# A change to a kernel

A Trainium2 kernel in raw Bass. Each change is traced through the code before it is run; then its result is given, and at the end why.

## The inputs

From the reference program:

~~~python
kernel_name = 'mk_decoder_preln_d1_seqx_r4_e86fe8'
~~~

The reference program's inputs, by name, type and shape:

~~~text
x: float32 [16, 256, 512]
fside_S2_0: float32 [256]
ctx_2048: float32 [16, 256, 512]
L0_attn_w_qkv: float32 [1536, 512]
L0_attn_w_proj: float32 [512, 512]
L0_xattn_k: float32 [32, 512]
L0_ffn_gate_w: float32 [512, 1536]
L0_ffn_up_w: float32 [512, 1536]
L0_ffn_down_w: float32 [1536, 512]
L0_ffn_gate_scale: float32 [1536]
L0_ffn_up_scale: float32 [1536]
L0_ffn_down_scale: float32 [512]
~~~

## The kernel

This version passes the check below. Parts that the changes do not touch are left out, as marked.

~~~python
from contextlib import ExitStack
import concourse.bass as bass
from concourse import mybir
F32 = mybir.dt.float32
F16 = mybir.dt.float16
BF16 = mybir.dt.bfloat16
I32 = mybir.dt.int32
ALU = mybir.AluOpType
ACT = mybir.ActivationFunctionType
AXIS = mybir.AxisListType
P = 128
RMAX = bass.bass_isa.ReduceOp.max
EPS = 1e-5
ROUND = 1.5 * 2.0 ** 23
# ... lines 15 to 21 left out
    def wait_ge(self, sem, value):
        if value > self.seen.get(sem, 0):
            self.eng.wait_ge(sem, value)
            self.seen[sem] = value
class Chain:
    def __init__(self, waits, sem):
        self.waits, self.sem, self.n = waits, sem, 0
# ... lines 29 to 33 left out
class Banks:
    def __init__(self, tiles):
        self.tiles, self.n, self.freed, self.of = tiles, 0, [None] * len(tiles), {}
    def take(self, key, waits, released_by):
        i = self.n % len(self.tiles)
        self.n += 1
        if self.freed[i] is not None:
            waits.wait_ge(*self.freed[i])
        self.freed[i] = released_by
        self.of[key] = self.tiles[i]
        return self.tiles[i]
def decoder_kernel(nc, x, skip, ctx_in, w_qkv, w_proj, k_turned, w_gate, w_up, w_down,
                   gate_scale, up_scale, down_scale, x1_dram, wq8_dram, out):
    V, S, G, T, Y = nc.vector, nc.scalar, nc.gpsimd, nc.tensor, nc.sync
    B, N, C = x.shape
    HEADS, D = 16, C // 16
    CB = C // P
    NT = N // P
# ... lines 52 to 59 left out
    GQ = C // P
# ... lines 61 to 65 left out
    NX, NPACK, NP = 8, 3, 3
    HIGH_ON_ACT = (1, 2, 3, 4, 5, 6, 7)
    with ExitStack() as ctx:
# ... lines 69 to 72 left out
        def signal(name):
            return ctx.enter_context(nc.semaphore(name))
        def signals(name, n):
            return [signal(f"{name}{i}") for i in range(n)]
# ... lines 77 to 94 left out
        misc_tiles = [pb(ctx, f"misc{i}", [P, 512], F32) for i in range(2)]
        part1 = ctx.enter_context(ExitStack())
        q = lambda *a: sb(part1, *a)
        misc1 = Banks(misc_tiles + [pb(part1, "misc2", [P, 512], F32)])
        wprojT = q("wprojT", [P, CB, C], BF16)
        x_sb = [q(f"x_sb{i}", [P, NT, C], F32) for i in range(NX)]
        oqT = q("oqT", [P, CB, N], BF16)
        wqkvT = q("wqkvT", [P, CB, 3 * C], BF16)
        qkt = [q(f"qkt{i}", [P, 2, N], F32) for i in range(3)]
# ... lines 104 to 109 stand in the diff
        mask_qk = q("mask_qk", [P, 2, P], BF16)
        mask_kq = q("mask_kq", [P, 4, P], BF16)
        pick = q("pick", [P, H_HEADS, P], BF16)
        with ExitStack() as prep:
            wraw = [sb(prep, f"wraw{i}", [P, WB, C], F32) for i in range(4)]
            tern = [sb(prep, f"tern{i}", [P, WB, C], BF16) for i in range(2)]
            wsums = sb(prep, "wsums", [P, 4], F32)
            rows_s = sb(prep, "rows_s", [2 * IB, P], F32)
        packs.append(q("pack2", [P, 2, R, GQ, N], F16))
        oraw = [q(f"oraw{i}", [P, NT, HEADS, VW + D], F32) for i in range(2)]
# ... lines 120 to 125 stand in the diff
        negmax = [q(f"negmax{i}", [P, NT, 32], F32) for i in range(2)]
        nmT = [q(f"nmT{i}", [P, N], BF16) for i in range(2)]
        pT = [q(f"pT{i}", [P, 6, P], F32) for i in range(3)]
        pH = [q(f"pH{i}", [P, 6, P], F16) for i in range(3)]
        pL = [q(f"pL{i}", [P, 6, P], F16) for i in range(2)]
        s_qk = pb(part1, "s_qk", [P, 8, P], F32)
        s_kq = pb(part1, "s_kq", [P, 8, P], F32)
        pv = pb(part1, "pv", [P, 512], F32)
        part1.close()
# ... lines 135 to 138 left out
        L = C
# ... lines 140 to 150 left out
        wd = q("wd", [P, IB, C], F16)
        down_bc = q("down_bc", [P, C], F32)
# ... lines 153 to 156 left out
        x_grp = [q(f"x_grp{i}", [P, GROUP, C], F32) for i in range(3)]
# ... lines 158 to 170 left out
        fn = [q(f"fn{i}", [P, C], F32) for i in range(2)]
        fnh = q("fnh", [P, GROUP, C], F16)
        fnl = q("fnl", [P, GROUP, C], F16)
# ... lines 174 to 177 left out
        fuL = [q(f"fuL{i}", [P, GN], F16) for i in range(IB - 4)]
        with ExitStack() as down_prep:
            d_raw = [sb(down_prep, f"d_raw{i}", [P, C], F32) for i in range(2)]
            d_pow = [sb(down_prep, f"d_pow{i}", [P, C], F32) for i in range(2)]
        fuL += [q(f"fuL{i}", [P, GN], F16) for i in range(IB - 4, IB)]
        yo = [q(f"yo{i}", [P, C], F32) for i in range(2)]
        x1_head = x1_dram.rearrange("(b h i) c -> h b i c", h=M_HEADS, i=M_POS)
        out_head = out.rearrange("b (h i) c -> h b i c", h=M_HEADS)
        ctx_head = ctx_in.rearrange("b (h i) c -> h b i c", h=M_HEADS)
# ... lines 187 to 198 stand in the diff
        wround_done, tern_done, wtr_pe = signal("wround"), signal("tern"), signal("wtr_pe")
        wT_act, wT_dve = signal("wT_act"), signal("wT_dve")
        tab_pe, tab_done = signal("tab_pe"), signal("tab")
        qk_pe, qk_scaled, qk_high, qk_low = signal("qk_pe"), signal("qk_scaled"), signal("qk_high"), signal("qk_low")
        packed = signals("packed", NPACK)
        v_pe, v_high, v_low = signal("v_pe"), signal("v_high"), signal("v_low")
        s_pe, max_done = signal("s_pe"), signal("max")
        negmax_done, mT_pe, mT_high, mT_low = signal("negmax"), signal("mT_pe"), signal("mT_high"), signal("mT_low")
        st_pe, exp_done = signal("st_pe"), signal("exp")
# ... lines 208 to 210 left out
        o_sum, o_round, c2_done = signal("o_sum"), signal("o_round"), signal("c2")
        oqT_pe, oqT_done = signal("oqT_pe"), signal("oqT")
        proj_pe, x1_done = signal("proj_pe"), signal("x1")
        fw_in, fw_stored = signals("fw_in", 2), signal("fw_stored")
        fw_mask, fw_pow_done, fw_scaled, fw_added, fw_taken = (signal("fw_mask"), signal("fw_pow"), signal("fw_scaled"),
                                                               signal("fw_added"), signal("fw_taken"))
        m_xin, m_cin, m_tin = signals("m_xin", GROUP), signal("m_cin"), signal("m_tin")
        m_xrows = signals("m_xrows", 2)
# ... lines 219 to 226 left out
        d_in = signals("d_in", 2)
# ... lines 228 to 230 left out
                                                   signal("f_n"), signal("f_nh"), signal("f_nl"))
        f_turned = signal("f_turned")
        f_tr, f_T, f_gu, f_silu, f_fuse = signal("f_tr"), signal("f_T"), signal("f_gu"), signal("f_silu"), signal("f_fuse")
        f_fh, f_fl, f_down, f_y, f_out = signal("f_fh"), signal("f_fl"), signal("f_down"), signal("f_y"), signal("f_out")
        f_stored = signals("f_stored", 2)
        PROB = HP + 4
        EXP, HIGH, LOW, WEIGH, WEIGHED = (PROB + i for i in (1, 2, 3, 4, 5))
        FINISH = WEIGHED + PAIRS
        LOAD_AHEAD = 3
# ... lines 240 to 251 stand in the diff
        def batches(t, begin, steps, first=0):
            for b in range(first, B):
                k = t - begin - b * PAIRS
                if 0 <= k < steps:
                    yield b, k
        def project_steps(t):
            for b, k in batches(t, PROJECT_AT, PAIRS + 9):
                if b > 0 or k >= PAIRS:
# ... lines 260 to 270 left out
        wq8 = wq8_dram.rearrange("m n p c -> m (n p c)").rearrange("m (n p c) -> m n p c", p=P, c=PIECE)
        def high_done(n):
            b, p = divmod(n, PAIRS)
            if p in HIGH_ON_ACT:
                return high_act, b * len(HIGH_ON_ACT) + HIGH_ON_ACT.index(p) + 1
            other = [i for i in range(PAIRS) if i not in HIGH_ON_ACT]
            return high_dve, b * len(other) + other.index(p) + 1
        def wT_ready(w, i):
# ... lines 279 to 285 stand in the diff
            w.wait_ge(qk_low, 4 * B)
            w.wait_ge(v_pe, 2 * B)
            for b in range(B - NPACK, B):
                w.wait_ge(packed[b % NPACK], 16 * 4 * R * (b // NPACK + 1))
        def scored(w):
            projected(w)
            w.wait_ge(s_pe, B * PAIRS)
            w.wait_ge(st_pe, B * PAIRS)
        def x1_stored_but_two(w):
            for b in range(B - NX, B - 2):
                w.wait_ge(x1_out[b % NX], 16 * (b // NX + 1))
        def x1_stored(w, t):
            x1_stored_but_two(w)
            w.wait_ge(x1_last[t], 32)
# ... lines 300 to 315 left out
        DOWN_END = [2 * IB + DOWN_ORDER.index((t, 1)) for t in range(GROUP)]
# ... lines 317 to 350 left out
        def tensor_program(tensor):
            w = Waits(tensor)
            def turn_weights(i):
                for ob in range(WB):
                    freed = (wT_act, 2 * i + ob // 2 + 1) if ob % 2 == 0 else (wT_dve, 2 * i + ob // 2 + 1)
                    w.wait_ge(const_done, C_BASE)
                    bank = misc1.take(("wT", i, ob), w, freed)[:].bitcast(BF16)
# ... lines 358 to 361 left out
            def weight_total(pieces, use):
                n = len(pieces)
                bank = misc1.take(("wtot", use), w, (wscale_done, use + 1))
# ... lines 365 to 367 left out
            def spread_c(b):
                bank = misc1.take(("cbc", b), w, (cbc_done, b + 1))
# ... lines 370 to 374 left out
            def turn_xq(b, j):
                w.wait_ge(xround_done, NT * (b + 1))
                bank = misc1.take(("xqT", b, j), w, (xqT_done, 2 * b + j + 1))
                for i in range(2):
                    cb = 2 * j + i
                    for t in range(NT):
                        made = T.transpose(bank[:, i * N + t * P:i * N + (t + 1) * P], xn[:, t, cb * P:(cb + 1) * P], ident[:])
                made.then_inc(xqT_pe, 1)
# ... lines 383 to 389 stand in the diff
                    for cb in range(CB):
                        made = T.matmul(bank[:, g * N:(g + 1) * N], wqkvT[:, cb, o0:o0 + P], xqT[b % 3][:, cb, :],
                                        start=cb == 0, stop=cb == CB - 1)
# ... lines 393 to 399 stand in the diff
                                    start=cb == 0, stop=cb == CB - 1)
                made.then_inc(v_pe, 1)
            def row_max(n):
                b, p = divmod(n, PAIRS)
                pack = packs[b % NPACK]
                w.wait_ge(const_done, C_PART1)
                w.wait_ge(max_done, n)
                w.wait_ge(packed[b % NPACK], 16 * 4 * R * (b // NPACK + 1))
# ... lines 408 to 415 left out
            def turn_max(use):
                bank = misc1.take(("mT", use), w, (mT_low, use + 1))
# ... lines 418 to 442 left out
            def weigh(n):
# ... lines 444 to 450 left out
                w.wait_ge(const_done, C_ONCE)
                w.wait_ge(pv_out, n)
                for t in range(NT):
                    for hh in range(2):
                        for mt in range(t + 1):
                            block, h = 2 * hh + t if mt == t else 4 + hh, 2 * p + hh
                            T.matmul(acc[:, t, hh, :], ph[:, block, :], v[:, mt, h, :], start=mt == 0, stop=False)
                            made = T.matmul(acc[:, t, hh, :], pl[:, block, :], v[:, mt, h, :], start=False, stop=mt == t)
# ... lines 459 to 471 stand in the diff
                                    start=cb == 0, stop=cb == CB - 1)
                made.then_inc(proj_pe, 1)
            def turn_c(h, banks):
                bank = banks.take(("cT", h), w, (m_cT, h + 1))
                w.wait_ge(m_cin, 16 * (h + 1))
                for lb in range(LB):
                    made = T.transpose(bank[:, lb * P:(lb + 1) * P], c_sb[:, lb * P:(lb + 1) * P], ident[:])
                made.then_inc(m_ctr, 1)
# ... lines 480 to 482 left out
            for j in range(2):
                turn_xq(0, j)
# ... lines 485 to 491 left out
            for j in range(2):
                turn_xq(1, j)
            bank = misc1.take("tab", w, (tab_done, 1))
            w.wait_ge(rows_in, 32)
            T.transpose(bank[:, 0:2 * IB], rows_s[:], ident[0:2 * IB, 0:2 * IB]).then_inc(tab_pe, 1)
            for t in STEPS:
                if (n := pair(t, WEIGH)) is not None:
                    weigh(n)
                if (n := pair(t, 0)) is not None:
                    row_max(n)
                if (n := pair(t, PROB)) is not None:
# ... lines 503 to 510 stand in the diff
                        if k in NEXT_TURN_AT:
                            turn_oq(b, NEXT_TURN_AT.index(k))
                        if k == NEXT_OUT_AT:
                            project_out(b, 0)
                    elif k == 0:
                        turn_oq(b, 0)
                        project_out(b, 0)
                        project_out(b - 1, 1)
                        turn_oq(b, 1)
                        project_out(b, 1)
                for b, k in project_steps(t):
                    if k < 4:
                        multiply_qk(b, k)
# ... lines 524 to 532 stand in the diff
                    if k == 1:
                        turn_max(use)
                if t == PREFETCHED_AT:
                    turn_c(0, misc1)
            misc2.freed[:] = misc1.freed[:2]
            w.wait_ge(*misc1.freed[2])
            w.wait_ge(max_done, B * PAIRS)
            def turn_v(h):
                bank = misc2.take(("vT", h), w, (m_vT, h + 1))
# ... lines 542 to 563 left out
            def mix(h, s):
# ... lines 565 to 569 left out
                elif n >= 6:
# ... lines 571 to 574 left out
                elif lb == 0:
                    made = T.matmul(to, tap(h, 0), keys_values(h, 0, half), start=True, stop=True)
                elif lb == 2:
                    w.wait_ge(m_own, 2 * (h - SHARED_FROM) + 1)
                    made = T.matmul(to, toep_own[:, 0, :], keys_values(h, 1, half), start=True, stop=True)
                elif lb == 1:
# ... lines 581 to 586 left out
            def turn_back(h):
                bank = misc2.take(("o", h), w, (m_x2, h + 1))
# ... lines 589 to 592 left out
            def turn_fn(gi, cb):
                bank = misc2.take(("fT", gi, cb), w, (f_T, cb + 1))
# ... lines 595 to 601 left out
            def gate_up(gi, ib, which):
# ... lines 603 to 608 left out
                bank = gu.take(("gu", gi, ib, which), w, freed)
# ... lines 610 to 614 left out
            def down(gi, t, second):
                w.wait_ge(d_taken, IB)
                n = IB * (gi + 1) if second else IB * gi + IB // 2 + 1
                if not second:
                    gu.take(("down", gi, t), w, (f_y, GROUP * gi + t + 1))
# ... lines 620 to 645 left out
                    if u < 2 * IB:
                        gate_up(gi, u // 2, u % 2)
                    else:
                        t, second = DOWN_ORDER[u - 2 * IB]
                        down(gi, t, second == 1)
                if h < M_HEADS - 1:
                    prepare(h + 1, s)
        def vector_program(vector):
            w = Waits(vector)
# ... lines 655 to 661 stand in the diff
                for t in range(NT):
                    chain.wait()
                    chain.step(V.bn_stats(stats[:, t, :], xs[:, t, :]))
                    chain.wait()
                    made = V.bn_aggr(sm[:, 2 * t:2 * t + 2], stats[:, t, :])
                    if t < NT - 1:
                        chain.step(made)
                made.then_inc(stats_done, 1)
            def max_in(b):
# ... lines 671 to 673 left out
                V.tensor_reduce(out=sm[:, 8:10], in_=xn[:], op=ALU.max, axis=AXIS.X, apply_absolute_value=True).then_inc(xmax_done, 1)
# ... lines 675 to 682 left out
            def weight_scale(n, at, use):
                w.wait_ge(wtot_pe, use + 1)
                bank = misc1.of["wtot", use]
                chain.step(V.tensor_reduce(out=ws[:, at:at + 1], in_=bank[:, 0:n], op=ALU.add, axis=AXIS.X))
                chain.wait()
                chain.step(V.tensor_scalar(ws[:, at:at + 1], ws[:, at:at + 1], 1.0 / (n * C * C), EPS, ALU.mult, ALU.max))
                chain.wait()
                V.reciprocal(ws[:, at + 1:at + 2], ws[:, at:at + 1]).then_inc(wscale_done, 1)
            def ternary(i):
                w.wait_ge(wround_done, i + 1)
                chain.step(V.tensor_scalar(wraw[i][:], wraw[i][:], ROUND - 1.0, ROUND + 1.0, ALU.max, ALU.min))
# ... lines 694 to 696 left out
                V.tensor_scalar(tern[i % 2][:], wraw[i][:], ROUND, None, ALU.subtract).then_inc(tern_done, 1)
                dst, o_first = (wqkvT, i * C) if i < 3 else (wprojT, 0)
                for ob in range(1, WB, 2):
                    w.wait_ge(wtr_pe, WB * i + ob + 1)
                    src = misc1.of["wT", i, ob][:].bitcast(BF16)[:, 0:CB * P].rearrange("p (c o) -> p c o", c=CB)
                    V.tensor_copy(dst[:, :, o_first + ob * P:o_first + (ob + 1) * P], src).then_inc(wT_dve, 1)
            def scale_qk(b, g2):
# ... lines 704 to 708 left out
                bank = misc1.of["qk", b, g2]
                V.tensor_tensor(qkt[n % 3][:], bank[:].rearrange("p (g n) -> p g n", g=2),
                                cbc[b % 2][:].unsqueeze(1).broadcast_to([P, 2, N]), ALU.mult).then_inc(qk_scaled, 1)
            def split_v(b, t):
                n, bank = 2 * b + t, misc1.of["v", b, t]
                w.wait_ge(v_pe, n + 1)
# ... lines 715 to 740 left out
            def low_max(use):
                nt, bank = nmT[use % 2], misc1.of["mT", use]
# ... lines 743 to 749 left out
            def finish(b, k):
                osmall = osmalls[b % 2]
                am, step, inv, c2 = (osmall[:, NT * j:NT * (j + 1)] for j in range(4))
                rl = osmall[:, 4 * NT:4 * NT + NT * HEADS].rearrange("p (t h) -> p t h", t=NT)
                if k == 0:
                    w.wait_ge(pv_out, PAIRS * (b + 1))
                    raw = oraw[b % 2]
                    V.reciprocal(rl, raw[:, :, :, D])
                    chain.step(V.tensor_tensor(raw[:, 0, :, 0:D], raw[:, 0, :, 0:D], raw[:, 0, :, VW:VW + D], ALU.add))
                elif k == 1:
# ... lines 760 to 766 stand in the diff
                    w.wait_ge(o_mult, b + 1)
                    if b >= 2:
                        w.wait_ge(ostep_done, b - 1)
                    V.tensor_reduce(out=am, in_=o_sb[:], op=ALU.max, axis=AXIS.X, apply_absolute_value=True).then_inc(omax_done, 1)
                elif k == 3:
                    w.wait_ge(ostep_done, b + 1)
                    V.reciprocal(inv, step).then_inc(oscale_done, 1)
                for t in range(NT):
                    if k == X1_AT[t] and b < B - 2:
                        w.wait_ge(c2_done, b + 1)
                        add_out(b, t)
            def add_out(b, t):
                xs, c2 = x_sb[b % NX], osmalls[b % 2][:, NT * 3:NT * 4]
                w.wait_ge(proj_pe, out_count(b, t))
                V.scalar_tensor_tensor(out=xs[:, t, :], in0=misc1.of["proj", b, t][:], scalar=c2[:, t:t + 1],
                                       in1=xs[:, t, :], op0=ALU.mult, op1=ALU.add).then_inc(x1_done, 1)
            def finish_last():
                b = B - 1
                osmall, raw = osmalls[b % 2], oraw[b % 2]
                am, step, inv, c2 = (osmall[:, NT * j:NT * (j + 1)] for j in range(4))
                rl = osmall[:, 4 * NT:4 * NT + NT * HEADS].rearrange("p (t h) -> p t h", t=NT)
                w.wait_ge(pv_out, PAIRS * B)
# ... lines 789 to 795 stand in the diff
                        w.wait_ge(o_sum, B)
                    V.tensor_tensor(o_sb[:, t, 0:C].rearrange("p (h d) -> p h d", d=D), raw[:, t, :, 0:D],
                                    rl[:, t, :].unsqueeze(2).broadcast_to([P, HEADS, D]), ALU.mult).then_inc(o_mult, 1)
                    w.wait_ge(o_mult, b + t + 1)
                    V.tensor_reduce(out=am[:, t:t + 1], in_=o_sb[:, t, :], op=ALU.max, axis=AXIS.X,
                                    apply_absolute_value=True).then_inc(omax_done, 1)
                    if t == 0:
                        w.wait_ge(ostep_done, b + 1)
# ... lines 804 to 855 left out
            chain.step(V.tensor_scalar(o_sb[:, :, C], ones[:, 0:NT], ws[:, 1:2], EPS, ALU.mult, ALU.mult))
            w.wait_ge(tab_pe, 1)
            V.tensor_copy(cols[:], misc1.of["tab"][:, 0:2 * IB]).then_inc(tab_done, 1)
            for t in STEPS:
# ... lines 860 to 866 left out
                for b, k in batches(t, FINISH, 14):
                    if b < B - 1:
                        finish(b, k)
                    elif k == 0:
                        finish_last()
                for b, k in project_steps(t):
                    if 1 <= k < 5:
                        scale_qk(b, k - 1)
                    if k in V_SPLIT_AT:
                        split_v(b, V_SPLIT_AT.index(k))
                for b, k in batches(t, NORM_AT, LOAD_AHEAD + 11, 2):
                    if k == LOAD_AHEAD:
                        stats_in(b)
                    elif k == LOAD_AHEAD + 4:
                        max_in(b)
                    elif k == LOAD_AHEAD + 5:
# ... lines 883 to 893 left out
            def prepare(h, k):
# ... lines 895 to 907 left out
                elif k == 1:
# ... lines 909 to 965 left out
            def norm(gi, k):
# ... lines 967 to 981 left out
                elif k == 2:
# ... lines 983 to 985 left out
            def unit(gi, u):
                if 2 <= u <= 2 * IB and u % 2 == 0:
                    fuse(gi, u // 2 - 1)
                if u - 1 in DOWN_END:
                    t = DOWN_END.index(u - 1)
# ... lines 991 to 1004 left out
            def fuse_bound():
# ... lines 1006 to 1008 left out
                chain.step(V.scalar_tensor_tensor(out=bound[:, 0:1], in0=bound[:, 0:1], scalar=4.0 * C * C, in1=bound[:, 1:2],
# ... lines 1010 to 1052 left out
        def scalar_program(scalar):
            w = Waits(scalar)
            def moments(b):
                sm = small[b % 4]
                w.wait_ge(stats_done, b + 1)
                S.activation(sm[:, 4:6], sm[:, 1:2 * NT:2], ACT.Copy, bias=EPS)
                S.activation(sm[:, 14:16], sm[:, 0:2 * NT:2], ACT.Copy, scale=-1.0).then_inc(var_done, 1)
            def step_in(b):
                sm = small[b % 4]
                w.wait_ge(xmax_done, b + 1)
                S.activation(sm[:, 12:14], sm[:, 8:10], ACT.Copy, scale=1.0 / 127.0).then_inc(c_done, 1)
            def normalise(b):
# ... lines 1065 to 1071 stand in the diff
            def round_in(b, t):
                sm = small[b % 4]
                w.wait_ge(xn_done, b + 1)
# ... lines 1075 to 1080 stand in the diff
                w.wait_ge(const_done, C_BASE)
                if b > 0:
                    w.wait_ge(cbc_pe, b)
                for t in range(NT):
                    made = S.activation(diag[:, t, :], ident[:], ACT.Copy, scale=sm[:, 12 + t:13 + t])
                made.then_inc(diag_done, 1)
            def copy_c(b):
                w.wait_ge(cbc_pe, b + 1)
                if b >= 2:
                    w.wait_ge(qk_scaled, 4 * (b - 1))
                S.activation(cbc[b % 2][:], misc1.of["cbc", b][:, 0:N], ACT.Copy).then_inc(cbc_done, 1)
            def copy_xqT(b, j):
                w.wait_ge(xqT_pe, 2 * b + j + 1)
                if b >= 3:
                    w.wait_ge(v_pe, 2 * (b - 2))
                src = misc1.of["xqT", b, j][:].rearrange("p (c n) -> p c n", c=2)
                S.activation(xqT[b % 3][:, 2 * j:2 * j + 2, :], src, ACT.Copy, bias=-ROUND).then_inc(xqT_done, 1)
            def round_weights(i):
# ... lines 1099 to 1101 left out
                S.activation(wraw[i][:], wraw[i][:], ACT.Copy, bias=ROUND, scale=ws[:, 2 * use + 1:2 * use + 2]).then_inc(wround_done, 1)
            def copy_weights(i):
                dst, o_first = (wqkvT, i * C) if i < 3 else (wprojT, 0)
                for ob in range(0, WB, 2):
                    w.wait_ge(wtr_pe, WB * i + ob + 1)
                    src = misc1.of["wT", i, ob][:].bitcast(BF16)[:, 0:CB * P].rearrange("p (c o) -> p c o", c=CB)
                    S.activation(dst[:, :, o_first + ob * P:o_first + (ob + 1) * P], src, ACT.Copy).then_inc(wT_act, 1)
            def high_qk(b, g2):
# ... lines 1110 to 1113 left out
                S.activation(qkhl[b % 2][:, qk, 0, g0:g0 + 2, :], qkt[n % 3][:], ACT.Copy).then_inc(qk_high, 1)
            def high_max(use):
# ... lines 1116 to 1119 left out
                S.activation(nmT[use % 2][0:32, :], misc1.of["mT", use][0:32, 0:N], ACT.Copy).then_inc(mT_high, 1)
            def exponentials(n):
# ... lines 1122 to 1125 left out
                S.activation(pT[n % NP][:], s_kq[:, 0:6, :], ACT.Exp, scale=ws[:, 4:5]).then_inc(exp_done, 1)
            def high_part(n):
# ... lines 1128 to 1130 left out
                S.activation(pH[n % NP][:], pT[n % NP][:], ACT.Copy).then_inc(high_act, 1)
            def weighed(n):
# ... lines 1133 to 1137 left out
                S.activation(oraw[b % 2][:, :, 2 * p:2 * p + 2, :], acc, ACT.Copy).then_inc(pv_out, 1)
            def finish(b, k):
                osmall = osmalls[b % 2]
                am, step, inv, c2 = (osmall[:, NT * j:NT * (j + 1)] for j in range(4))
                if k == 3:
                    w.wait_ge(omax_done, b + 1)
                    if b >= 2:
                        w.wait_ge(c2_done, b - 1)
                    S.activation(step, am, ACT.Copy, scale=1.0 / 127.0).then_inc(ostep_done, 1)
                for t in range(NT):
                    if k == OUT_ROUND_AT[t]:
                        w.wait_ge(oscale_done, b + 1)
                        S.activation(o_sb[:, t, 0:C], o_sb[:, t, 0:C], ACT.Copy, bias=ROUND, scale=inv[:, t:t + 1]).then_inc(o_round, 1)
                if k == OUT_ROUND_AT[1]:
                    if b >= 2:
# ... lines 1153 to 1165 stand in the diff
                b = B - 1
                osmall = osmalls[b % 2]
                am, step, inv, c2 = (osmall[:, NT * j:NT * (j + 1)] for j in range(4))
                w.wait_ge(c2_done, b - 1)
                w.wait_ge(x1_done, out_count(b - 2, 1))
                for t in range(NT):
                    w.wait_ge(omax_done, b + t + 1)
                    S.activation(step[:, t:t + 1], am[:, t:t + 1], ACT.Copy, scale=1.0 / 127.0).then_inc(ostep_done, 1)
                    w.wait_ge(oscale_done, b + t + 1)
                    S.activation(o_sb[:, t, 0:C], o_sb[:, t, 0:C], ACT.Copy, bias=ROUND, scale=inv[:, t:t + 1]).then_inc(o_round, 1)
                    if t == 0:
                        w.wait_ge(ostep_done, b + 1)
                    else:
                        copy_oqT(b, 0)
                        w.wait_ge(ostep_done, b + 2)
                    S.activation(c2[:, t:t + 1], step[:, t:t + 1], ACT.Copy, scale=ws[:, 5:6]).then_inc(c2_done, 1)
                copy_oqT(b, 1)
            def scale_piece(n):
                w.wait_ge(fw_pow_done, n + 1)
                S.activation(fw_pow[n % 2][:], fw_pow[n % 2][:], ACT.Copy, scale=FP8_STEP).then_inc(fw_scaled, 1)
            def turn_taps(h):
# ... lines 1187 to 1189 left out
                S.activation(toep[h % 2][:], hankel[:, ::-1], ACT.Copy).then_inc(m_toep, 1)
            def copy_cT(h, banks):
# ... lines 1192 to 1195 left out
                S.activation(cT[h % 2][:].rearrange("p a b -> p (a b)"), banks.of["cT", h][:], ACT.Copy).then_inc(m_cT, 1)
            S.dma_start(rows_s[0:IB, :], gate_scale.rearrange("(b p) -> b p", p=P)).then_inc(rows_in, 16)
            S.dma_start(rows_s[IB:2 * IB, :], up_scale.rearrange("(b p) -> b p", p=P)).then_inc(rows_in, 16)
            S.dma_start(skips[:].rearrange("p h i -> p (h i)"), skip.rearrange("(o n) -> o n", o=1).broadcast_to([P, N])).then_inc(skips_in, 16)
# ... lines 1200 to 1209 left out
            for j in range(2):
                copy_xqT(0, j)
# ... lines 1212 to 1225 left out
            for j in range(2):
                copy_xqT(1, j)
            for t in STEPS:
# ... lines 1229 to 1234 left out
                for b, k in batches(t, FINISH, 14):
                    if b < B - 1:
                        finish(b, k)
                    elif k == 0:
# ... lines 1239 to 1242 left out
                for b, k in batches(t, NORM_AT, LOAD_AHEAD + 11, 2):
                    if k == LOAD_AHEAD + 1:
                        moments(b)
                    if k == LOAD_AHEAD + 3:
                        normalise(b)
                    if k == LOAD_AHEAD + 5:
                        step_in(b)
                    for i in range(NT):
                        if k == LOAD_AHEAD + X_ROUND_AT[i]:
# ... lines 1252 to 1260 stand in the diff
                    if k == 2:
                        high_max(use)
                if (n := piece(t, FACTOR_AT)) is not None:
                    scale_piece(n)
                if t == PREFETCHED_AT:
                    projected(w)
                    turn_taps(0)
                    copy_cT(0, misc1)
            scored(w)
            def prepare(h, k):
                if k == 0 and h > 0:
                    turn_taps(h)
                elif k == 2:
# ... lines 1274 to 1276 left out
                    S.activation(v_sb[:], xs, ACT.Identity, bias=sm[:, 9:10], scale=sm[:, 8:9]).then_inc(m_v, 1)
                    if h > 0:
                        copy_cT(h, misc2)
                elif k == 3:
# ... lines 1281 to 1284 left out
                    S.activation(vT[:].rearrange("p a b -> p (a b)"), misc2.of["vT", h][:], ACT.Copy).then_inc(m_vT, 1)
            def copy_shared(h, s):
# ... lines 1287 to 1289 left out
                S.activation(shared[s][:], shared_bank[:], ACT.Copy).then_inc(m_shc, 1)
            def silu(gi, ib):
# ... lines 1292 to 1296 left out
                S.activation(sil[n % 2][:], gu.of["gu", gi, ib, 0][:], ACT.Silu, scale=gs[:, ib:ib + 1]).then_inc(f_silu, 1)
            def high_fu(gi, ib):
# ... lines 1299 to 1302 left out
                S.activation(fuH[:, ib, :], fu[n % 2][:], ACT.Copy).then_inc(f_fh, 1)
            def norm(gi, k):
                sm = fstat[gi % 2]
                rstd, shift = sm[:, 6 + 2 * GROUP:6 + 3 * GROUP], sm[:, 6 + 3 * GROUP:6 + 4 * GROUP]
                if k in (2, 3):
                    for t in (2 * (k - 2), 2 * (k - 2) + 1):
# ... lines 1309 to 1312 left out
                        S.activation(fn[n % 2][:], x_grp[gi % 3][:, t, :], ACT.Identity, bias=shift[:, t:t + 1],
# ... lines 1314 to 1317 left out
                        S.activation(fnh[:, t, :], fn[n % 2][:], ACT.Copy).then_inc(f_nh, 1)
                elif k in (5, 6) and gi == GROUPS - 1:
                    for cb in (2 * (k - 5), 2 * (k - 5) + 1):
# ... lines 1321 to 1324 left out
                        S.activation(fT[:, cb, :, :], src, ACT.Copy).then_inc(f_T, 1)
# ... lines 1326 to 1346 left out
        def gpsimd_program(gpsimd):
# ... lines 1348 to 1355 left out
            G.memset(xn[:, :, C], EPS).then_inc(const_done, 1)
# ... lines 1357 to 1416 left out
            for t in STEPS:
# ... lines 1418 to 1424 left out
                for b, k in batches(t, NORM_AT, LOAD_AHEAD + 11, 2):
                    if k == LOAD_AHEAD + 2:
# ... lines 1427 to 1505 left out
            def norm(gi, k):
# ... lines 1507 to 1510 left out
                elif k in (3, 4):
# ... lines 1512 to 1517 left out
            def unit(gi, u):
# ... lines 1519 to 1522 left out
                if u - 2 in DOWN_END:
                    t = DOWN_END.index(u - 2)
# ... lines 1525 to 1543 left out
                    unit(gi, u)
                for gi, k in groups(g, GROUP_NORM_AT, NORM_STEPS):
                    norm(gi, k)
                if h < M_HEADS - 1:
                    prepare(h + 1, s)
                if (ib := down_block(g, 1)) is not None:
                    down_weights(ib)
        def sync_program(sync):
            w = Waits(sync)
# ... lines 1553 to 1559 stand in the diff
                w.wait_ge(qk_high, 4 * (b + 1))
                w.wait_ge(qk_low, 4 * (b + 1))
                if b >= NPACK:
                    w.wait_ge(st_pe, PAIRS * (b - NPACK + 1))
                for r in range(R):
                    for j in range(4):
# ... lines 1566 to 1571 stand in the diff
            def store_x1(b):
                w.wait_ge(x1_done, 2 * (b + 1))
                Y.dma_start(x1_dram[b * N:(b + 1) * N, :].rearrange("(t p) c -> p t c", p=P),
                            x_sb[b % NX][:]).then_inc(x1_out[b % NX], 16)
            def load_piece(n):
                if n >= PIECES:
                    return
                m, at = divmod(n, PIECES // 2)
                cb, o = divmod(at, INNER // PIECE)
# ... lines 1581 to 1583 left out
                Y.dma_start(fw_raw[n % 2][:], (w_gate, w_up)[m][cb * P:(cb + 1) * P, o * PIECE:(o + 1) * PIECE]).then_inc(fw_in[n % 2], 16)
            def store_piece(n):
                m, at = divmod(n, PIECES // 2)
                w.wait_ge(fw_taken, n + 1)
                Y.dma_start(wq8[m, at], fw_out[:]).then_inc(fw_stored, 16)
            def load_ctx(h):
                w.wait_ge(m_ctr, h)
                Y.dma_start(c_sb[:], ctx_head[h]).then_inc(m_cin, 16)
            def load_taps(h):
                w.wait_ge(m_toep, h)
                turned = bass.AP(tensor=k_turned.tensor, offset=h * k_turned.shape[1], ap=[[1, P], [1, L]])
                Y.dma_start(hankel[:], turned).then_inc(m_tin, 16)
            load_x(0)
            qkv_view = w_qkv.rearrange("(g t p) c -> g p t c", p=P, t=WB)
            for i in range(3):
                Y.dma_start(wraw[i][:], qkv_view[i]).then_inc(wraw_in[i], 16)
            load_x(1)
            Y.dma_start(wraw[3][:], w_proj.rearrange("(g t p) c -> g p t c", p=P, t=WB)[0]).then_inc(wraw_in[3], 16)
            for t in range(NORM_AT + 2 * PAIRS, PROJECT_AT):
                for b, k in batches(t, NORM_AT, LOAD_AHEAD + 11, 2):
                    if k == 0:
                        load_x(b)
# ... lines 1606 to 1617 stand in the diff
                    load_piece(0)
                    load_piece(1)
                if (n := piece(t, STORE_AT)) is not None:
                    store_piece(n)
                    load_piece(n + 2)
                if t == PREFETCH_AT:
                    projected(w)
                    load_ctx(0)
                    load_taps(0)
            def load_first(h):
                x1_stored_but_two(w)
                Y.dma_start(x_grp[0][0:(B - 2) * M_POS, h, :], x1_head[h, 0:B - 2]).then_inc(m_xin[h], 16)
            def load_rows(b, h):
                w.wait_ge(x1_done, out_count(b, 0))
                Y.dma_start(x_grp[0][b * M_POS:(b + 1) * M_POS, h, :],
                            x_sb[b % NX][h * M_POS:(h + 1) * M_POS, 0, :]).then_inc(m_xrows[h], 16)
            def load_x1(h):
# ... lines 1635 to 1638 left out
                Y.dma_start(x_grp[gi % 3][:, h % GROUP, :], x1_head[h]).then_inc(m_xin[h % GROUP], 16)
# ... lines 1640 to 1643 left out
            def gate_up_load(k):
                m, cb = divmod(k, CB)
                n = INNER // PIECE
                Y.dma_start((wg, wu)[m][:, cb, :].rearrange("p (n c) -> p n c", c=PIECE),
                            wq8[m, cb * n:(cb + 1) * n].rearrange("n p c -> p n c")).then_inc(gate_up_in, 16)
            def down_load(ib):
                if ib >= 2:
                    w.wait_ge(d_taken, ib - 1)
                Y.dma_start(d_raw[ib % 2][:], w_down[ib * P:(ib + 1) * P, :]).then_inc(d_in[ib % 2], 16)
            def turn_fn(gi, t):
# ... lines 1654 to 1656 left out
                for part, src in ((0, fnh), (1, fnl)):
                    Y.dma_start(fT[:, :, part, t * P:(t + 1) * P], src[:, t, :], transpose=True).then_inc(f_turned, 16)
            def store_out(gi, t):
                n = GROUP * gi + t
                w.wait_ge(f_out, n + 1)
                Y.dma_start(out_head[n], yo[n % 2][:]).then_inc(f_stored[n % 2], 16)
# ... lines 1663 to 1673 left out
            Y.dma_start(down_bc[:], down_scale.rearrange("(o c) -> o c", o=1).broadcast_to([P, C])).then_inc(down_in, 16)
            for g in range(ALL_STEPS):
# ... lines 1676 to 1689 left out
                for gi, u in groups(g, UNIT_AT, UNIT_STEPS):
                    if u - 3 in DOWN_END:
                        store_out(gi, DOWN_END.index(u - 3))
# ... lines 1693 to 1702 left out
def kernel(**inputs):
# ... lines 1704 to 1716 left out
    x1 = nc.dram_tensor("x1_scratch", (b * n, c), F32, kind="Internal").ap()
# ... lines 1718 to 1722 left out
~~~

## The check

Each version is built for the chip and then run in the instruction-level simulator with its race detector on. The run must end, and the outputs must be finite and agree with the reference within bounds. A version can fail by a data race, a semaphore race, a deadlock, NaN or inf, wrong values, a read of memory that it has not written, or a refusal by the build. The simulator fills memory that was never written with NaN and refuses most reads of bytes that still belong to an earlier tile.

## Change 1, to the kernel above

~~~diff
--- before.py
+++ after.py
@@ -104,6 +104,7 @@
         qkhl = [q(f"qkhl{i}", [P, 2, 2, GQ, N], F16) for i in range(2)]
         xn = q("xn", [P, NT, C + 1], F32)
         xqT = [q(f"xqT{i}", [P, CB, N], BF16) for i in range(3)]
+        xq16 = q("xq16", [P, NT, C], BF16)
         diag = q("diag", [P, NT, P], F32)
         cbc = [q(f"cbc{i}", [P, N], F32) for i in range(2)]
         packs = [q(f"pack{i}", [P, 2, R, GQ, N], F16) for i in range(2)]
@@ -120,6 +121,7 @@
         fw_raw = [q(f"fw_raw{i}", [P, PIECE], F32) for i in range(2)]
         fw_pow = [q(f"fw_pow{i}", [P, PIECE], F32) for i in range(2)]
         o_sb = q("o_sb", [P, NT, C + 1], F32)
+        oq16 = [q("oq16", [P, C], BF16), o_sb[:, 0, 0:C // 2].bitcast(BF16)]
         fw_out = q("fw_out", [P, PIECE], F16)
         vHL = [q(f"vHL{i}", [P, NT, HEADS, VW + D], F16) for i in range(3)]
         blockmax = [q(f"blockmax{i}", [P, PAIRS, 6], F32) for i in range(2)]
@@ -187,12 +189,13 @@
         const_done = signal("const_done")
         C_IDENT, C_BASE, C_PART1, C_ONCE = 2, 7, 16, 21
         rows_in = signal("rows_in")
-        x_in, x1_out, x1_last = signals("x_in", NX), signals("x1_out", NX), signals("x1_last", NT)
+        x_in, x1_out, x1_last = signals("x_in", 4), signals("x1_out", NX), signals("x1_last", NT)
         wraw_in = signals("wraw_in", 4)
         vec_step, act_step, pool_step = signal("vec_step"), signal("act_step"), signal("pool_step")
         stats_done, var_done, shift_done, xn_done = signal("stats"), signal("var"), signal("shift"), signal("xn")
         xmax_done, c_done, inv_done = signal("xmax"), signal("c"), signal("inv")
         xround_done, diag_done = signal("xround"), signal("diag")
+        x_cast, x_turned, o_cast, o_turned = signal("x_cast"), signal("x_turned"), signal("o_cast"), signals("o_turned", NT)
         cbc_pe, cbc_done, xqT_pe, xqT_done = signal("cbc_pe"), signal("cbc"), signal("xqT_pe"), signal("xqT")
         wsum_done, wtot_pe, wscale_done = signal("wsum"), signal("wtot_pe"), signal("wscale")
         score_scale_done = signal("score_scale")
@@ -240,12 +243,34 @@
         NORM_AT, PROJECT_AT = -2 * PAIRS - 8 - LOAD_AHEAD, -PAIRS - 5
         PREFETCH_AT, PREFETCHED_AT = B * PAIRS - 2, B * PAIRS + PROB
         STEPS = range(PROJECT_AT, B * PAIRS + FINISH + 5)
-        OUT_ROUND_AT, OUT_TURN_AT, OUT_COPY_AT, OUT_AT, X1_AT = (4, 5), (6, 7), (7, 8), (10, 11), (11, 12)
+        OUT_ROUND_AT, OUT_CAST_AT, OUT_TURN_AT, OUT_AT, X1_AT = (4, 5), (5, 6), (6, 7), (10, 11), (11, 12)
         NEXT_TURN_AT, NEXT_COPY_AT, NEXT_OUT_AT = (5, 6), (6, 7), 7
         def out_count(b, t):
             return 2 * b + t + 1 if b < B - 2 else 2 * (B - 2) + 2 * t + b - (B - 2) + 1
-        X_ROUND_AT, X_TURN_AT, X_COPY_AT = (6, 7), (8, 9), (9, 10)
+        X_ROUND_AT, X_CAST_AT, X_TURN_AT = (6, 7), (7, 8), (8, 9)
+        X_TURNED_FROM, O_TURNED_TO = 2, B - 2
         V_AT, V_SPLIT_AT = (13, 15), (14, 16)
+        def x_is_turned(w, b):
+            if b < X_TURNED_FROM:
+                w.wait_ge(xqT_done, 2 * b + 2)
+            else:
+                w.wait_ge(x_turned, 16 * NT * (b - X_TURNED_FROM + 1))
+        def x_is_read(w, b):
+            if b < X_TURNED_FROM:
+                w.wait_ge(xqT_pe, 2 * (b + 1))
+            else:
+                w.wait_ge(x_cast, NT * (b - X_TURNED_FROM + 1))
+        def o_is_turned(w, b, t):
+            if b < O_TURNED_TO:
+                w.wait_ge(o_turned[t], 16 * (b + 1))
+            else:
+                w.wait_ge(oqT_done, NT * (b - O_TURNED_TO) + t + 1)
+        def o_is_read(w, b):
+            if b < O_TURNED_TO:
+                for t in range(NT):
+                    w.wait_ge(o_turned[t], 16 * (b + 1))
+            else:
+                w.wait_ge(oqT_pe, NT * (b - O_TURNED_TO + 1))
         def pair(t, lag):
             n = t - lag
             return n if 0 <= n < B * PAIRS else None
@@ -279,7 +304,8 @@
             w.wait_ge(wT_act, 2 * i + 2)
             w.wait_ge(wT_dve, 2 * i + 2)
         def projected(w):
-            w.wait_ge(xqT_pe, 2 * B)
+            x_is_read(w, B - 1)
+            x_is_turned(w, B - 1)
             w.wait_ge(cbc_pe, B)
             w.wait_ge(qk_scaled, 4 * B)
             w.wait_ge(qk_high, 4 * B)
@@ -383,7 +409,7 @@
             def multiply_qk(b, g2):
                 qk, g0 = g2 // 2, (g2 % 2) * 2
                 bank = misc1.take(("qk", b, g2), w, (qk_scaled, 4 * b + g2 + 1))
-                w.wait_ge(xqT_done, 2 * b + 2)
+                x_is_turned(w, b)
                 wT_ready(w, qk)
                 for g in range(2):
                     o0 = qk * C + (g0 + g) * P
@@ -393,7 +419,7 @@
                 made.then_inc(qk_pe, 1)
             def multiply_v(b, t):
                 bank = misc1.take(("v", b, t), w, (v_low, 2 * b + t + 1))
-                w.wait_ge(xqT_done, 2 * b + 2)
+                x_is_turned(w, b)
                 wT_ready(w, 2)
                 for cb in range(CB):
                     made = T.matmul(bank[:], xqT[b % 3][:, cb, t * P:(t + 1) * P], wqkvT[:, cb, 2 * C:3 * C],
@@ -459,13 +485,13 @@
                 made.then_inc(pv_pe, 1)
             def turn_oq(b, t):
                 w.wait_ge(o_round, NT * b + t + 1)
-                bank = misc1.take(("oqT", b, t), w, (oqT_done, 2 * b + t + 1))
+                bank = misc1.take(("oqT", b, t), w, (oqT_done, NT * (b - O_TURNED_TO) + t + 1))
                 for cb in range(CB):
                     made = T.transpose(bank[:, cb * P:(cb + 1) * P], o_sb[:, t, cb * P:(cb + 1) * P], ident[:])
                 made.then_inc(oqT_pe, 1)
             def project_out(b, t):
                 bank = misc1.take(("proj", b, t), w, (x1_done, out_count(b, t)))
-                w.wait_ge(oqT_done, 2 * b + t + 1)
+                o_is_turned(w, b, t)
                 wT_ready(w, 3)
                 for cb in range(CB):
                     made = T.matmul(bank[:], oqT[:, cb, t * P:(t + 1) * P], wprojT[:, cb, :],
@@ -503,8 +529,6 @@
                     probabilities(n)
                 for b, k in batches(t, FINISH, 14):
                     if b < B - 2:
-                        if k in OUT_TURN_AT:
-                            turn_oq(b, OUT_TURN_AT.index(k))
                         if k in OUT_AT:
                             project_out(b, OUT_AT.index(k))
                     elif b == B - 2:
@@ -524,9 +548,6 @@
                     elif k in V_AT:
                         multiply_v(b, V_AT.index(k))
                 for b, k in batches(t, NORM_AT, LOAD_AHEAD + 11, 2):
-                    for j in range(2):
-                        if k == LOAD_AHEAD + X_TURN_AT[j]:
-                            turn_xq(b, j)
                     if k == LOAD_AHEAD + 9:
                         spread_c(b)
                 for use, k in halves(t):
@@ -655,7 +676,7 @@
             chain = Chain(w, vec_step)
             def stats_in(b):
                 xs, sm = x_sb[b % NX], small[b % 4]
-                w.wait_ge(x_in[b % NX], 16 * (b // NX + 1))
+                w.wait_ge(x_in[b % 4], 16 * (b // 4 + 1))
                 if b >= 4:
                     w.wait_ge(v_low, 2 * (b - 3))
                     w.wait_ge(diag_done, b - 3)
@@ -760,7 +781,7 @@
                     chain.wait()
                     w.wait_ge(o_sum, b + 1)
                     if b > 0:
-                        w.wait_ge(oqT_pe, 2 * b)
+                        o_is_read(w, b - 1)
                     V.tensor_tensor(o_sb[:, :, 0:C].rearrange("p t (h d) -> p t h d", d=D), oraw[b % 2][:, :, :, 0:D], rl.unsqueeze(3).broadcast_to([P, NT, HEADS, D]),
                                     ALU.mult).then_inc(o_mult, 1)
                 elif k == 2:
@@ -789,7 +810,7 @@
                 chain.step(V.reciprocal(rl, raw[:, :, :, D]))
                 chain.step(V.tensor_tensor(raw[:, 0, :, 0:D], raw[:, 0, :, 0:D], raw[:, 0, :, VW:VW + D], ALU.add))
                 chain.wait()
-                w.wait_ge(oqT_pe, 2 * b)
+                o_is_read(w, b - 1)
                 w.wait_ge(ostep_done, b - 1)
                 for t in range(NT):
                     if t == 1:
@@ -1065,7 +1086,7 @@
                 xs, sm = x_sb[b % NX], small[b % 4]
                 w.wait_ge(shift_done, b + 1)
                 if b > 0:
-                    w.wait_ge(xqT_pe, 2 * b)
+                    x_is_read(w, b - 1)
                 for t in range(NT):
                     made = S.activation(xn[:, t, 0:C], xs[:, t, :], ACT.Identity, bias=sm[:, 6 + t:7 + t], scale=sm[:, 4 + t:5 + t])
                 made.then_inc(xn_done, 1)
@@ -1075,6 +1096,19 @@
                 w.wait_ge(c_done, b + 1)
                 w.wait_ge(inv_done, b + 1)
                 S.activation(xn[:, t, 0:C], xn[:, t, 0:C], ACT.Copy, bias=ROUND, scale=sm[:, 10 + t:11 + t]).then_inc(xround_done, 1)
+            def cast_x(b, t):
+                w.wait_ge(xround_done, NT * b + t + 1)
+                if b > X_TURNED_FROM:
+                    w.wait_ge(x_turned, 16 * NT * (b - X_TURNED_FROM))
+                S.activation(xq16[:, t, :], xn[:, t, 0:C], ACT.Copy, bias=-ROUND).then_inc(x_cast, 1)
+            def cast_out(b, t):
+                w.wait_ge(o_round, NT * b + t + 1)
+                if b > 0:
+                    for i in range(NT):
+                        w.wait_ge(o_turned[i], 16 * b)
+                if t > 0:
+                    w.wait_ge(o_cast, NT * b + t)
+                S.activation(oq16[t][:], o_sb[:, t, 0:C], ACT.Copy, bias=-ROUND).then_inc(o_cast, 1)
             def diagonal(b):
                 sm = small[b % 4]
                 w.wait_ge(c_done, b + 1)
@@ -1153,13 +1187,14 @@
                         w.wait_ge(x1_done, 2 * (b - 1))
                     w.wait_ge(ostep_done, b + 1)
                     S.activation(c2, step, ACT.Copy, scale=ws[:, 5:6]).then_inc(c2_done, 1)
-                copy_at = NEXT_COPY_AT if b == B - 2 else OUT_COPY_AT
-                if k in copy_at:
-                    copy_oqT(b, copy_at.index(k))
+                if b < O_TURNED_TO:
+                    if k in OUT_CAST_AT:
+                        cast_out(b, OUT_CAST_AT.index(k))
+                elif k in NEXT_COPY_AT:
+                    copy_oqT(b, NEXT_COPY_AT.index(k))
             def copy_oqT(b, t):
-                w.wait_ge(oqT_pe, 2 * b + t + 1)
-                if b > 0:
-                    w.wait_ge(proj_pe, out_count(b - 1, t))
+                w.wait_ge(oqT_pe, NT * (b - O_TURNED_TO) + t + 1)
+                w.wait_ge(proj_pe, out_count(b - 1, t))
                 src = misc1.of["oqT", b, t][:].rearrange("p (c n) -> p c n", c=CB)
                 S.activation(oqT[:, :, t * P:(t + 1) * P], src, ACT.Copy, bias=-ROUND).then_inc(oqT_done, 1)
             def finish_last():
@@ -1252,9 +1287,9 @@
                             round_in(b, i)
                     if k == LOAD_AHEAD + 8:
                         diagonal(b)
-                    for j in range(2):
-                        if k == LOAD_AHEAD + X_COPY_AT[j]:
-                            copy_xqT(b, j)
+                    for i in range(NT):
+                        if k == LOAD_AHEAD + X_CAST_AT[i]:
+                            cast_x(b, i)
                     if k == LOAD_AHEAD + 10:
                         copy_c(b)
                 for use, k in halves(t):
@@ -1553,7 +1588,7 @@
             def load_x(b):
                 if b >= NX:
                     w.wait_ge(x1_out[b % NX], 16 * (b // NX))
-                Y.dma_start(x_sb[b % NX][:], x[b].rearrange("(t p) c -> p t c", p=P)).then_inc(x_in[b % NX], 16)
+                Y.dma_start(x_sb[b % NX][:], x[b].rearrange("(t p) c -> p t c", p=P)).then_inc(x_in[b % 4], 16)
             def pack_qk(b):
                 pack = packs[b % NPACK]
                 hl = qkhl[b % 2][:].rearrange("p q l g n -> p (q l) g n")
@@ -1566,6 +1601,16 @@
                         q_part, k_part = j // 2, j % 2
                         Y.dma_start(pack[j * D:(j + 1) * D, :, r, :, :],
                                     hl[r * D:(r + 1) * D, q_part:3 + k_part:2 + k_part - q_part, :, :]).then_inc(packed[b % NPACK], 16)
+            def turn_x(b, t):
+                w.wait_ge(x_cast, NT * (b - X_TURNED_FROM) + t + 1)
+                if b >= 3:
+                    w.wait_ge(v_pe, 2 * (b - 2))
+                Y.dma_start(xqT[b % 3][:, :, t * P:(t + 1) * P], xq16[:, t, :], transpose=True).then_inc(x_turned, 16)
+            def turn_out(b, t):
+                w.wait_ge(o_cast, NT * b + t + 1)
+                if b > 0:
+                    w.wait_ge(proj_pe, out_count(b - 1, t))
+                Y.dma_start(oqT[:, :, t * P:(t + 1) * P], oq16[t][:], transpose=True).then_inc(o_turned[t], 16)
             def store_half(b, t):
                 w.wait_ge(x1_done, out_count(b, t))
                 Y.dma_start(x1_dram[b * N + t * P:b * N + (t + 1) * P, :], x_sb[b % NX][:, t, :]).then_inc(x1_last[t], 16)
@@ -1606,12 +1651,17 @@
             pack_qk(0)
             for t in STEPS:
                 for b, k in batches(t, FINISH, 14):
+                    if b < O_TURNED_TO and k in OUT_TURN_AT:
+                        turn_out(b, OUT_TURN_AT.index(k))
                     if b < B - 2 and k == X1_AT[1]:
                         store_x1(b)
                 for b, k in project_steps(t):
                     if k == 7:
                         pack_qk(b)
                 for b, k in batches(t, NORM_AT, LOAD_AHEAD + 11, 2):
+                    for i in range(NT):
+                        if k == LOAD_AHEAD + X_TURN_AT[i]:
+                            turn_x(b, i)
                     if k == 0:
                         load_x(b)
                 if t == 0:
~~~

### Trace

1. Hunks in order.
- Buffers: `xq16` [P, NT, C] BF16 goes before `diag`. `oq16` is one new [P, C] BF16 tile plus a BF16 view of `o_sb[:, 0, 0:C // 2]`.
- Semaphores: `x_in` shrinks from NX=8 to 4. `x_cast`, `x_turned`, `o_cast` and two `o_turned` are added.
- Timing tuples: cast slots replace copy slots, and four helper waits are added. `projected` uses them.
- PE: `multiply_qk` and `multiply_v` wait through `x_is_turned`. `turn_oq` is renumbered from B-2, `project_out` uses `o_is_turned`, and the loop turns of x and of early out are removed.
- Vector: `x_in[b % 4]` and `o_is_read`.
- ACT: `x_is_read` in `normalise`, new `cast_x` and `cast_out`, and `copy_oqT` only for the last two batches.
- Sync: `load_x` on `x_in[b % 4]`, new `turn_x` and `turn_out`, and their calls.

2. Constants. HEADS=16 and pairs of heads give PAIRS=8, consistent with HIGH_ON_ACT listing 1..7. With LOAD_AHEAD=3, NORM_AT=-27 and PROJECT_AT=-13. The index `[:, 4 * NT...]`, `sm[:, 8:10]` and two transposes of 2 blocks per xqT bank give NT=2, CB=4, C=512, N=256.

3. Can a shared `x_in[b % 4]` be met by the wrong load? `load_x(4)` reuses x_in[0] at step -27+32=5. Before it on the sync queue stands `turn_x(2,1)` at step -27+16+12=1, which waits `x_cast` 2. That cast follows `xround` of batch 2, which waits `inv_done` and `xn_done`, hence vector's `stats_in(2)`, and vector had passed its wait for batch 0 earlier. In the middle, `load_x(b+4)` is at 8b+5 and `turn_x(b+2,1)` at 8b+1, so the same chain holds. Load b is fully landed (wait 16*(b//4+1)) before load b+4 is issued. No two loads of one semaphore are in flight.

4. `x_turned` is raised by two DMAs at once, t=0 and t=1. The Trainium skill's DMA page warns that two DMAs in flight on one semaphore make a partial count meaningless. Which counts are waited for? `16 * NT * (b - 2 + 1)`, i.e. 32, 64, ... Batch 3's turn needs `x_cast` 3, and `cast_x(3,0)` first waits `x_turned` 16*2*1=32. So batch 3 cannot contribute to the count 32; each wait is for the full sum of everything issued.

5. xq16 reuse. `cast_x(b, t)` overwrites it after x_turned covers batch b-1, both halves. RAW: `turn_x(b,t)` waits `x_cast` 2(b-2)+t+1. For b=2, 1 and 2; for b=B-1, 2(B-3)+1 and +2. Casts are issued in that order at k=LOAD_AHEAD+7, +8. Holds.

6. xn reuse. `normalise(2)` waits `xqT_pe` 4, raised by turn_xq(0,·) and (1,·), which remain in the prologue. `normalise(3)` waits `x_cast` 2; these casts sit at offsets 10 and 11 of batch 2, while normalise(3) is at 8+6=14. The cast is now the only remaining transposition reader of xn, and its completion is waited for. The writer side is complete too: `cast_x` waits `xround_done` 2b+t+1.

7. xqT reuse. `turn_x(b)` for b>=3 waits `v_pe` 2(b-2), i.e. multiply_v(b-3,1), the last reader of slot b%3; multiply_qk(b-3) precedes it on PE, where matmuls complete in program order. Consumer: step 8b-13 for multiply_qk, after turn_x at 8b-16 and 8b-15. `x_is_turned(w, b)` gives 32(b-1). For b=0,1 it is xqT_done 2, 4 from the surviving copy_xqT. Agrees.

8. Transpose legality. `xqT[b % 3][:, :, t * P:(t + 1) * P]` is [128, 4, 128], source [128, 512] of 2 bytes, issued from sync. `turn_fn` in the passing code has the same shape, destination form and width. HWDGE, SBUF destination, 2-byte dtype, 128 partitions: within the page's constraints. Offsets are 256 bytes per t. Values are integers up to 127, exact in BF16.

9. Do two transpose streams meet? Printed transposes are `turn_x`, `turn_out` and `turn_fn`, all on `Y`. The page counts the transposes issued from SP as one stream, so the silent corruption does not arise among them.

10. The aliased oq16[1]. cast_out(b,1) writes 1024 bytes over the head of o_sb[:, 0, :]. Is row 0 still needed? Its reader cast_out(b,0) is waited for by `w.wait_ge(o_cast, NT * b + t)` = 2b+1. The max reduce finished before `ostep_done` and `oscale_done`, which the rounding waited for. The source of cast_out(b,1) is row 1, starting 2052 bytes further on, so no self overlap. The EPS column at index 512 lies outside 0:256.

11. Next write of o_sb: vector finish(b+1, 1) calls `o_is_read(w, b)`, both `o_turned` at 16(b+1), so both DMAs have read. oq16[0] is rewritten by cast_out(b+1,0) after `o_turned[i]` 16(b+1). Each o_turned semaphore has one DMA in flight.

12. oqT. turn_out(b,t) waits proj_pe out_count(b-1,t), the read of the same columns. PE waits o_turned[t] 16(b+1). Transition: copy_oqT(B-2,t) waits oqT_pe t+1 and proj_pe of B-3, which itself followed the DMA. copy_oqT(B-1,t) waits oqT_pe 3, 4. turn_oq bank releases are oqT_done 1, 2, 3, 4 in copy order. finish(B-2,1) waits o_turned 16(B-2); finish_last waits `oqT_pe` 2. All counts match.

13. Deadlock? Sync now blocks on `turn_out` at k=6,7 for casts at 5,6, and on turn_x one step after its cast. proj_pe of b-1 comes at steps 2,3 of b. pack_qk(b) at 8b-6 stands behind only waits of earlier steps or store_x1, whose vector add does not need that step's sync work. cast_out(b) needs turns one batch back. Every new edge points to an earlier step, so no cycle appears.

14. PSUM. Fewer takes from misc1 make the third previous taker older; `freed` and `of` follow the rotation by themselves, and `misc2.freed[:] = misc1.freed[:2]` carries it over. The last holders are released by ordinary counts.

15. Left-over waits. `xqT_pe, 2 * B` in projected is replaced with x_is_read(B-1), count 2(B-2), and x_turned 32(B-2), both reached. No other printed line keeps an old count of oqT_done or xqT_pe.

16. Space and aliasing. Growth is 2048+1024 bytes per partition; the total cannot be formed from the printed lines. The insertions shift part-1 tiles against the tiles placed after `part1.close()`. xq16 sits among tiles guarded by `projected`, which now includes its last reader. oq16 sits beside o_sb; its last read is turn_out(B-3,0). Tiles after `oq16` move away from prep. The guards of the later tiles there are left out, so nothing is claimed about them.

17. Weighing. No printed line leaves an access open. The riskiest new access is the cast_out(b,1) write into o_sb row 0, closed by `w.wait_ge(o_cast, NT * b + t)` before it and `o_is_read` after it. The residual risk is a race from the shifted overlay in unseen guards. The forecast is a pass.

Verdict before the run: it passes the check (chance of passing: 77 in 100).

### Result

The version passed the check. It also gave the right result on a Trainium2 chip.

## Why change 1 passed

A near version failed with a semaphore race:

~~~text
SemaphoreRace: PE (I-5589) waits for semaphore $135 o_turned >= 432, which can be met by SP (I-20322) (incremented it to 432) and also by SP (I-20325) (incremented it to 448): on hardware the wait may pass after either.
~~~

From that version to this one:

~~~diff
--- before.py
+++ after.py
@@ -196,5 +196,5 @@
         xmax_done, c_done, inv_done = signal("xmax"), signal("c"), signal("inv")
         xround_done, diag_done = signal("xround"), signal("diag")
-        x_cast, x_turned, o_cast, o_turned = signal("x_cast"), signal("x_turned"), signal("o_cast"), signal("o_turned")
+        x_cast, x_turned, o_cast, o_turned = signal("x_cast"), signal("x_turned"), signal("o_cast"), signals("o_turned", NT)
         cbc_pe, cbc_done, xqT_pe, xqT_done = signal("cbc_pe"), signal("cbc"), signal("xqT_pe"), signal("xqT")
         wsum_done, wtot_pe, wscale_done = signal("wsum"), signal("wtot_pe"), signal("wscale")
@@ -263,10 +263,11 @@
         def o_is_turned(w, b, t):
             if b < O_TURNED_TO:
-                w.wait_ge(o_turned, 16 * (NT * b + t + 1))
+                w.wait_ge(o_turned[t], 16 * (b + 1))
             else:
                 w.wait_ge(oqT_done, NT * (b - O_TURNED_TO) + t + 1)
         def o_is_read(w, b):
             if b < O_TURNED_TO:
-                w.wait_ge(o_turned, 16 * NT * (b + 1))
+                for t in range(NT):
+                    w.wait_ge(o_turned[t], 16 * (b + 1))
             else:
                 w.wait_ge(oqT_pe, NT * (b - O_TURNED_TO + 1))
@@ -1104,5 +1105,6 @@
                 w.wait_ge(o_round, NT * b + t + 1)
                 if b > 0:
-                    w.wait_ge(o_turned, 16 * NT * b)
+                    for i in range(NT):
+                        w.wait_ge(o_turned[i], 16 * b)
                 if t > 0:
                     w.wait_ge(o_cast, NT * b + t)
@@ -1609,5 +1611,5 @@
                 if b > 0:
                     w.wait_ge(proj_pe, out_count(b - 1, t))
-                Y.dma_start(oqT[:, :, t * P:(t + 1) * P], oq16[t][:], transpose=True).then_inc(o_turned, 16)
+                Y.dma_start(oqT[:, :, t * P:(t + 1) * P], oq16[t][:], transpose=True).then_inc(o_turned[t], 16)
             def store_half(b, t):
                 w.wait_ge(x1_done, out_count(b, t))
~~~

The easiest place to break was the completion count of the two output turns. `turn_out(b, 0)` and `turn_out(b, 1)` are two transposing DMAs from SP, and no wait on the first one's completion stands between them.

The near version raised a single `o_turned` for both, and PE waited `16 * (NT * b + t + 1)`. With NT=2, 432 = 16·27 gives b=13, t=0, and 448 = 16·28 is the t=1 turn. The message's two SP instructions are therefore likely those turns. The second turn's increments could satisfy the wait before the first had landed.

Here `.then_inc(o_turned[t], 16)` gives each half its own semaphore, waited for at `16 * (b + 1)`. The next increment of the same semaphore is fenced. `cast_out(b + 1, 0)` waits for both semaphores at 16(b+1), and `turn_out(b + 1, t)` waits for `o_cast`.

`x_turned` stays shared but safe. Every wait on it takes a whole batch, a multiple of 32, and `cast_x(b, t)` blocks the next batch's turns until then.

The rule comes from the message and from the Trainium skill's DMA page: one semaphore per in-flight slot, because early engine completions of a later DMA can fill an earlier count.

The trace in hindsight. The forecast was right. Step 11 decided it ("Each o_turned semaphore has one DMA in flight"), with steps 4 and 5 covering `x_turned`. Step 11 states this briefly; the fence behind it is `cast_out`'s wait on both semaphores.



Recounted: 32(b-1) for `x_is_turned`; turns at 8b-16 and 8b-15 against `multiply_qk` at 8b-13; row 1 at 2052 bytes; `oqT_pe` 1 to 4.

Steps 9, 14 and 16 rested partly on left-out lines. The pass settles the check's side of step 16's doubt about the shifted tiles, and the correct chip run supports it there.

To carry over. When a copy through an engine is replaced by several DMAs per batch, check for each wait whether its count covers every DMA that can be in flight on that semaphore. A wait for part of them is safe only if each other DMA's increment is ordered after the wait or after the increments that the wait counts. Where neither holds, use a semaphore per slot, with the slot's next DMA fenced behind the previous full count or behind the wait.
